# A change to a kernel

A Trainium2 kernel in Tile for eight cores. Each change is traced through the code before it is run; then its result is given, and at the end why.

## The inputs

From the reference program:

~~~python
kernel_name = 'mk_conv_preact_d1_conv_nchw256_54c41c'
~~~

The reference program's inputs, by name, type and shape, before any split over the cores:

~~~text
x: bfloat16 [64, 256, 28, 28]
L0_conv_M: bfloat16 [256, 256, 3, 3]
L0_conv_Z: bfloat16 [8, 256, 256, 3, 3]
L0_conv_alpha: bfloat16 [256, 1, 1]
L0_conv_rv: bfloat16 [1, 8]
~~~

## The kernel

This version passes the check below.

~~~python
import ml_dtypes
import numpy as np
from concourse import mybir
from concourse.libnrt import PhysicalAddress, logical_to_physical_core_id
from concourse.replica_groups import get_dma_mask_from_physical
CORES = ("core_a", "core_b", "hbm")
BF = mybir.dt.bfloat16
F32 = mybir.dt.float32
F16 = mybir.dt.float16
ALU = mybir.AluOpType
ACT = mybir.ActivationFunctionType
AX = mybir.AxisListType
GROUPS = [list(range(8))]
SLOTS = 12
GROUP, LAG = 6, 3
ROUNDS = 32
CREDITS = -(-(ROUNDS - SLOTS) // GROUP)
Q = 392
NI = 8
HW = 784
T = 14
W = 28
ORDER = (0, 3, 1, 2)
def input_shard_spec():
    return {
        "x": (CORES, None, None, None),
        "L0_conv_M": (CORES, None, None, None),
        "L0_conv_Z": (None, CORES, None, None, None),
    }
def _tables():
    p = np.arange(96)[:, None]
    c = np.zeros((96, 41), np.float32)
    c[:, 0:32] = p % 32 == np.arange(32)
    c[:, 32:40] = p // 32 == np.arange(8) % 3
    c[64:96, 40] = 1.0
    p = np.arange(128)[:, None]
    g = np.where(p // 8 == np.arange(128) // 8, -1.0, 0.0)
    return c, g.astype(ml_dtypes.bfloat16)
def kernel(tc, ins, outs):
    nc = tc.nc
    x, M, Z = ins["x"], ins["L0_conv_M"], ins["L0_conv_Z"]
    alpha, rv = ins["L0_conv_alpha"], ins["L0_conv_rv"]
    out = outs[0]
    tab_d, neg_d = (nc.inline_tensor(t, name=f"table{k}") for k, t in enumerate(_tables()))
    from contextlib import ExitStack
    with ExitStack() as st:
        const = st.enter_context(tc.sbuf_pool(name="const", bufs=1))
        upool = st.enter_context(tc.sbuf_pool(name="u", bufs=3))
        rpool = st.enter_context(tc.sbuf_pool(name="r", bufs=2))
        tmp = st.enter_context(tc.sbuf_pool(name="tmp", bufs=2))
        opool = st.enter_context(tc.sbuf_pool(name="o", bufs=3))
        psum = st.enter_context(tc.psum_pool(name="ps", bufs=4))
        zt = [const.tile([96, 3, 1152], BF, name=f"zt{ic}") for ic in range(2)]
        xt = [const.tile([128, 2, HW], BF, name=f"x{i}") for i in range(NI)]
        tab = const.tile([96, 41], F32, name="tab")
        neg32 = const.tile([128, 128], F32, name="neg32")
        neg = const.tile([128, 128], BF, name="neg")
        rvb = const.tile([96, 8], BF, name="rvb")
        pk = const.tile([96, 9], F32, name="pk")
        coef = const.tile([96, 3], F32, name="coef")
        rsel = const.tile([96, 3, 32], BF, name="rsel")
        al_b = const.tile([128, 2], BF, name="al_b")
        al = const.tile([128, 2], F32, name="al")
        nal = const.tile([128, 2], F32, name="nal")
        zero = const.tile([128, 512], BF, name="zero")
        gate = const.tile([1, 2], BF, name="gate")
        sg0 = const.tile([128, 1], BF, name="sg0")
        PAIRS = ((0, 3), (1, 2))
        g1 = [const.tile([128, 32, 3], BF, name=f"g1_{ic}") for ic in range(2)]
        gsum = [const.tile([128, 32, 3], BF, name=f"gsum{ic}") for ic in range(2)]
        wmine = [[const.tile([128, 32, 6], BF, name=f"wm{ic}{k}") for k in range(2)] for ic in range(2)]
        wall = [[const.tile([128, 256, 6], BF, name=f"wall{ic}{k}") for k in range(2)] for ic in range(2)]
        slots = [const.tile([128, 7, Q], BF, name=f"slot{k}")
                 for k in range(SLOTS)]
        zf = Z.rearrange("k o i a b -> (k o) (i a b)")
        mf = M.rearrange("o i a b -> o (i a b)")
        def load_x(eng, i):
            eng.dma_start(xt[i][:], x[i].rearrange("(h p) a b -> p h (a b)", p=128))
        st.enter_context(tc.manual_schedule())
        nc.vector.memset(zero[:], 0.0)
        nc.scalar.dma_start(tab[:], tab_d[:])
        for ic in range(2):
            cols = slice(ic * 1152, ic * 1152 + 1152)
            nc.sync.dma_start(zt[ic][:, 0:2, :], zf[0:192, cols].rearrange("(g p) f -> p g f", p=96))
            if ic == 0:
                nc.sync.dma_start(rvb[:], rv[0:1, :].to_broadcast([96, 8]))
            nc.sync.dma_start(zt[ic][0:64, 2, :], zf[192:256, cols])
            nc.sync.dma_start(zt[ic][64:96, 2, :], mf[:, cols])
        nc.sync.dma_start(neg[:], neg_d[:])
        for ic in range(2):
            nc.sync.dma_start(xt[0][:, ic, :], x[0, 128 * ic:128 * ic + 128].rearrange("p a b -> p (a b)"))
        load_x(nc.sync, 1)
        with nc.allow_non_contiguous_dma(reason="two values per partition"):
            nc.sync.dma_start(al_b[:], alpha.rearrange("(h p) a b -> p (h a b)", p=128))
        cc = st.enter_context(tc.collective(
            replica_groups=GROUPS, shared_outs=[w[:] for half in wall for w in half] + [s[:] for s in slots],
            sems=4 + SLOTS + CREDITS))
        nc.scalar.activation(sg0[:], zero[:, 0:1], ACT.Sign)
        warm = psum.tile([128, 512], F32, name="warm", tag="A")
        def keep_warm(n):
            for _ in range(n):
                nc.tensor.matmul(warm[:], zero[:, 0:128], zero[:], start=True, stop=True)
        keep_warm(8)
        nc.vector.tensor_copy(pk[:, 8:9], tab[:, 40:41])
        nc.vector.tensor_tensor(pk[:, 0:8], rvb[:], tab[:, 32:40], op=ALU.mult)
        nc.vector.tensor_reduce(coef[:], pk[:].rearrange("p (g b) -> p g b", b=3), axis=AX.X, op=ALU.add)
        nc.vector.tensor_tensor(rsel[:], tab[:, 0:32].unsqueeze(1).to_broadcast([96, 3, 32]),
                                coef[:].unsqueeze(2).to_broadcast([96, 3, 32]), op=ALU.mult)
        nc.gpsimd.tensor_copy(neg32[:], neg[:])
        def weight_banks():
            return {ky: psum.tile([128, 512], F32, name=f"wps{ky}", tag="B") for ky in (0, 2, 1)}
        def weight_sums(ic, wps, groups):
            for g in groups:
                for ky in (0, 2, 1):
                    for kx in range(3):
                        nc.tensor.matmul(
                            wps[ky][:, kx * 32:kx * 32 + 32],
                            zt[ic][:, g, 3 * ky + kx::9],
                            rsel[:, g, :],
                            start=(g == 0 and kx == 0), stop=(g == 2 and kx == 2), skip_group_check=True,
                        )
        def weight_signs(ic, wps):
            for ky, dst in ((0, wmine[ic][0][:, :, 0:3]), (2, wmine[ic][0][:, :, 3:6]), (1, g1[ic][:])):
                nc.scalar.activation(
                    dst.rearrange("p j k -> p k j"),
                    wps[ky][:, 0:96].rearrange("p (k j) -> p k j", j=32), ACT.Sign)
        def weight_transform(ic):
            (m0, m1) = (w[:] for w in wmine[ic])
            nc.vector.tensor_tensor(gsum[ic][:], m0[:, :, 0:3], m0[:, :, 3:6], op=ALU.add)
            nc.vector.tensor_tensor(gsum[ic][:], gsum[ic][:], g1[ic][:], op=ALU.add)
            nc.vector.tensor_scalar(m1[:, :, 0:3], gsum[ic][:], 0.5, None, op0=ALU.mult)
            nc.vector.tensor_tensor(m1[:, :, 3:6], m1[:, :, 0:3], g1[ic][:], op=ALU.subtract)
        def gather(ic, k):
            sem = cc.sems[2 * ic + k]
            inc = cc.remote_dma_broadcast_einops(
                wall[ic][k][:].rearrange("p (r j) c -> p r (j c)", r=8),
                wmine[ic][k][:].rearrange("p j c -> p (j c)"),
                remote_sem=sem, repeat="R p f -> S p R f")
            cc.wait_inc(sem, inc, acquire=[wall[ic][k][:]])
        def sums_on_pe(i, ic):
            mps = psum.tile([128, 112], F32, name="mps", tag="A")
            for c in range(7):
                nc.tensor.matmul(mps[:], neg[:], xt[i][:, ic, c * 112:c * 112 + 112],
                                 start=(c == 0), stop=(c == 6))
            return mps
        def reduced(nsum, ic, mps):
            nc.vector.tensor_reduce(nsum[:, ic:ic + 1], mps[:], axis=AX.X, op=ALU.add)
        def sums_on_act(i, ic, part):
            junk = rpool.tile([128, HW], BF, name="junk", tag="junk")
            nc.scalar.activation(junk[:], xt[i][:, ic, :], ACT.Copy, accum_out=part[:, ic:ic + 1])
        def signs(i, r, nsum, ic, rows=slice(0, 28)):
            px = slice(W * rows.start, W * rows.stop)
            nc.scalar.activation(r[:, ic, px], xt[i][:, ic, px], ACT.Sign,
                                 bias=nsum[:, ic:ic + 1], scale=float(8 * HW))
        def new_r():
            return rpool.tile([128, 2, HW], BF, name="r")
        def new_u():
            return upool.tile([128, 2, 4, T, W], BF, name="u")
        def transform(r, u, pos, c=slice(0, 2), t0=0, t1=T):
            rr = r[:].rearrange("p c (t e w) -> p c t e w", t=T, e=2)
            ev, od = rr[:, c, :, 0, :], rr[:, c, :, 1, :]
            if pos == 0:
                a = max(t0, 1)
                nc.vector.tensor_tensor(u[:, c, 0, a:t1], od[:, :, a - 1:t1 - 1], od[:, :, a:t1], op=ALU.subtract)
                if t0 == 0:
                    nc.vector.tensor_scalar(u[:, c, 0, 0], od[:, :, 0], -1.0, None, op0=ALU.mult)
            elif pos == 3:
                b = min(t1, T - 1)
                nc.vector.tensor_tensor(u[:, c, 3, t0:b], ev[:, :, t0 + 1:b + 1], ev[:, :, t0:b], op=ALU.subtract)
                if t1 == T:
                    nc.vector.tensor_scalar(u[:, c, 3, T - 1], ev[:, :, T - 1], -1.0, None, op0=ALU.mult)
            else:
                nc.vector.tensor_tensor(u[:, c, pos, t0:t1], od[:, :, t0:t1], ev[:, :, t0:t1],
                                        op=ALU.add if pos == 1 else ALU.subtract)
        spans = {1: (slice(0, W), slice(0, W)), 0: (slice(1, W), slice(0, W - 1)),
                 2: (slice(0, W - 1), slice(1, W))}
        def banks(own=False):
            pa, pb = psum.tile([128, 2, 256], F32, name="pa", tag="A"), psum.tile([128, 2, 256], F32, name="pb", tag="B")
            return pa, pb, psum.tile([128, 2, 256], F32, name="pc", tag="B") if own else pb
        def matmuls(step, u, acc, pos, ic, start, stop):
            i, oh, t0, m = step
            pair, k = next((p, p.index(pos)) for p in PAIRS if pos in p)
            out_rows = acc[{1: 0, 2: 0, 0: 1, 3: 2}[pos]][:, k, 0:m * W].rearrange("p (t w) -> p t w", t=m)
            for n, kx in enumerate((1, 0, 2)):
                so, si = spans[kx]
                nc.tensor.matmul(
                    out_rows[:, :, so],
                    wall[ic][pair == (1, 2)][:, 128 * oh:128 * oh + 128, 3 * k + kx],
                    u[:, ic, pos, t0:t0 + m, si],
                    start=start and n == 0, stop=stop and n == 2, skip_group_check=True,
                )
        def conv(step, u, acc, part=None):
            for pos in (1, 2, 0, 3):
                if part is not None and pos == 3:
                    nc.tensor.matmul(acc[1][:, 0, 200:200 + part.shape[1]], neg32[:], part[:], start=True, stop=True)
                for ic in range(2):
                    matmuls(step, u, acc, pos, ic, ic == 0, ic == 1)
        def nsum_of(s, n):
            nsum = const.tile([128, n], F32, name=f"nsum{s}")
            nc.scalar.copy(nsum[:], acc[s][1][:, 0, 200:200 + n])
            return nsum
        def output(step, acc, quick, first):
            i, oh, t0, m = step
            pa, pb, pc = acc
            f = m * W
            ot = opool.tile([128, Q], BF, name="ot")
            x_px = xt[i][:, oh, 2 * W * t0:2 * W * t0 + 2 * f]
            x_rows = x_px.rearrange("p (t e w) -> p e t w", t=m, e=2)
            ot_rows = ot[:, 0:2 * f].rearrange("p (t e w) -> p e t w", t=m, e=2)
            t2 = tmp.tile([128, 7, 2, W], F32, name="t2")
            def add(o, p, scale, rest):
                nc.vector.scalar_tensor_tensor(
                    o, p[:, 0:f].rearrange("p (t w) -> p t w", t=m), scale[:, oh:oh + 1], rest, op0=ALU.mult, op1=ALU.add)
            if first:
                for k in range(2):
                    add(t2[:, 0:m, k], (pb, pc)[k][:, k], al, x_rows[:, k])
                for k in range(2):
                    add(t2[:, 0:m, k], pa[:, 0], al, t2[:, 0:m, k])
                for k in range(2):
                    add(ot_rows[:, k], pa[:, 1], (al, nal)[k], t2[:, 0:m, k])
                return ot
            c12 = tmp.tile([128, 2, 196], F16, name="c12")
            nc.scalar.copy(c12[:, :, 0:f], pa[:, :, 0:f])
            sd = tmp.tile([128, 2, 196], F16, name="sd")
            nc.vector.tensor_tensor(sd[:, 0, 0:f], c12[:, 0, 0:f], c12[:, 1, 0:f], op=ALU.add)
            nc.vector.tensor_tensor(sd[:, 1, 0:f], c12[:, 0, 0:f], c12[:, 1, 0:f], op=ALU.subtract)
            sd_rows = sd[:, :, 0:f].rearrange("p e (t w) -> p e t w", t=m)
            pb_rows = pb[:, :, 0:f].rearrange("p e (t w) -> p e t w", t=m)
            if quick:
                for k in range(2):
                    add(t2[:, 0:m, k], sd[:, k], al, x_rows[:, k])
                for k in range(2):
                    add(ot_rows[:, k], (pb, pc)[k][:, k], al, t2[:, 0:m, k])
                return ot
            nc.vector.tensor_tensor(t2[:, 0:m].rearrange("p t e w -> p e t w"), pb_rows, sd_rows, op=ALU.add)
            nc.vector.scalar_tensor_tensor(
                ot[:, 0:2 * f], t2[:, 0:m].rearrange("p t e w -> p (t e w)"), al[:, oh:oh + 1],
                x_px, op0=ALU.mult, op1=ALU.add)
            return ot
        o5 = out.rearrange("(r i) (h p) a b -> i h p r (a b)", r=8, p=128)
        credits, rounds = [], []
        def deliver(step, ot):
            i, oh, t0, m = step
            n = len(rounds)
            rounds.append(None)
            slot = slots[n % SLOTS]
            f = 2 * W * m
            px = slice(2 * W * t0, 2 * W * t0 + f)
            g, first = divmod(n - SLOTS, GROUP)
            if g >= 0 and first == 0:
                cc.wait_inc(cc.sems[4 + SLOTS + g], credits[g], block_collective=True)
            for arm in tc.SwitchCoreId([mybir.EngineType.Pool, mybir.EngineType.SP], n=256):
                rank = arm.logical % 8
                root = arm.logical - rank
                def phys(r):
                    return logical_to_physical_core_id(root + r, arm.node_id_4, trn_type="TRN2")
                mask = [get_dma_mask_from_physical(phys(r), phys(0)) for r in range(8)]
                if rank:
                    dpa = PhysicalAddress.from_phys(phys(0), node_id=arm.node_id_4)
                    cc.remote_dma(slot[:, rank - 1, 0:f], ot[:, 0:f], remote_sem=cc.sems[4 + n % SLOTS],
                                  pid=dpa.pnc, routing_id=dpa.rid, dma_engine_mask=mask[rank])
                    if 0 < n < 4:
                        nc.sync.dma_start(gate[:], ot[0:1, 0:2])
                        load_x(nc.sync, 4 + n)
                else:
                    if n == 0:
                        for k in range(5, NI):
                            load_x(nc.sync, k)
                    nc.sync.dma_start(o5[i, oh, :, 0, px], ot[:, 0:f])
                    cc.wait_inc(cc.sems[4 + n % SLOTS], sum(bin(m).count("1") for m in mask[1:]), acquire=[slot[:]])
                    nc.sync.dma_start(o5[i, oh, :, 1:8, px], slot[:, :, 0:f])
            g, left = divmod(n - LAG - GROUP + 1, GROUP)
            if left == 0 and 0 <= g < CREDITS:
                free = [slots[k % SLOTS][:] for k in range(GROUP * g, GROUP * g + GROUP)]
                credit = cc.remote_sem_update_broadcast(cc.sems[4 + SLOTS + g], release=free)
                credits.append(credit.ins.remote_sem_inc())
        steps = [(i, oh, t0, 7) for i in range(NI) for t0 in (0, 7) for oh in range(2)]
        acc, rs, us, parts, nsums = {}, {}, {}, {}, {}
        def start(s):
            acc[s] = banks(i_of(s) == NI - 1)
            conv(steps[s], us[steps[s][0]], acc[s], parts.get(s))
        i_of = lambda s: steps[s][0]
        def finish(s):
            deliver(steps[s], output(steps[s], acc[s], i_of(s) == NI - 1, s < 2))
        before, behind = {}, {}
        total_at = {}
        def at(table, s, *what):
            table.setdefault(s, []).append(what)
        batches = {(2,): (3, 1), (3,): (6, 3), (4, 5): (10, 6), (6, 7): (18, 14)}
        batch_of = {}
        for batch, (total, first) in batches.items():
            total_at[batch] = total
            for k, j in enumerate(batch):
                batch_of[j] = batch
                for ic in range(2):
                    at(before, first + 2 * k + ic, "sum", j, ic)
                    at(behind, max(4 * j - 8, total) + ic, "sign", j, ic)
                for k4, pos in enumerate((1, 2, 0, 3)):
                    at(behind, 4 + (k4 + 1) // 2 if j == 2 else 4 * j - 5 + k4, "u", j, pos)
        sums = {}
        def prepare(what, j, k):
            if what == "sum":
                batch = batch_of[j]
                if (j, k) == (batch[0], 0):
                    sums[batch] = tmp.tile([128, 2 * len(batch)], F32, name="part")
                    parts[total_at[batch]] = sums[batch]
                sums_on_act(j, k, sums[batch][:, 2 * batch.index(j):])
            elif what == "sign":
                if k == 0:
                    rs[j] = new_r()
                signs(j, rs[j], nsums[j], k)
            else:
                if j not in us:
                    us[j] = new_u()
                transform(rs[j], us[j], k)
        rs[0], us[0], rs[1], us[1] = new_r(), new_u(), new_r(), new_u()
        n0, n1 = (const.tile([128, 2], F32, name=f"n{i}") for i in range(2))
        wps = weight_banks()
        weight_sums(0, wps, range(3))
        weight_signs(0, wps)
        gather(0, 0)
        weight_transform(0)
        gather(0, 1)
        wps = weight_banks()
        weight_sums(1, wps, range(2))
        m0 = []
        for ic in range(2):
            keep_warm(1)
            m0.append(sums_on_pe(0, ic))
        weight_sums(1, wps, (2,))
        for ic in range(2):
            reduced(n0, ic, m0[ic])
            signs(0, rs[0], n0, ic, slice(0, 16))
        weight_signs(1, wps)
        gather(1, 0)
        for ic in range(2):
            for pos in ORDER:
                transform(rs[0], us[0], pos, slice(ic, ic + 1), 0, 7)
            if ic == 0:
                weight_transform(1)
                gather(1, 1)
        m1 = [sums_on_pe(1, ic) for ic in range(2)]
        for ic in range(2):
            signs(0, rs[0], n0, ic, slice(16, 28))
        nc.sync.dma_start(gate[:], wmine[1][1][0:1, 0, 4:6])
        for i in (2, 3, 4):
            load_x(nc.sync, i)
        acc[0], acc[1] = banks(), banks()
        for ic in range(2):
            for pair in PAIRS:
                for s in range(2):
                    for pos in pair:
                        matmuls(steps[s], us[0], acc[s], pos, ic, ic == 0 and pos == pair[0], ic == 1 and pos == pair[1])
        for ic in range(2):
            reduced(n1, ic, m1[ic])
            signs(1, rs[1], n1, ic)
        for s in range(len(steps)):
            for one in before.get(s, ()):
                prepare(*one)
            if s == 0:
                for pos in ORDER:
                    transform(rs[0], us[0], pos, t0=7)
                nc.vector.tensor_copy(al[:], al_b[:])
                nc.vector.tensor_scalar(nal[:], al_b[:], -1.0, None, op0=ALU.mult)
            if 1 < s + 1 < len(steps):
                start(s + 1)
            for batch, at_step in total_at.items():
                if at_step == s:
                    nsum = nsum_of(s, 2 * len(batch))
                    for k, j in enumerate(batch):
                        nsums[j] = nsum[:, 2 * k:2 * k + 2]
            finish(s)
            if s in (0, 1):
                for pos in (1, 2) if s == 0 else (0, 3):
                    transform(rs[1], us[1], pos)
            for one in behind.get(s, ()):
                prepare(*one)
~~~

## The check

Each version is built for the chip and then run in the instruction-level simulator with its race detector on. The run must end, and the outputs must be finite and agree with the reference within bounds. A version can fail by a data race, a semaphore race, a deadlock, NaN or inf, wrong values, a read of memory that it has not written, or a refusal by the build. The simulator fills memory that was never written with NaN and refuses most reads of bytes that still belong to an earlier tile. Tile gives a tile its slot at its first write; tiles of one tag take their slots in the order in which the code first writes them, while other ready work may be reordered; a deadlock over slots is found when the kernel is built. The race detector takes semaphore waits and drains, with what follows from them, as order. Queue order serves between TensorE's matmuls and transposes, except in the row-tile case below; on another engine it does not order a compute instruction's write after an earlier compute instruction's read, whatever the distance. It also counts as data races, when nothing orders them, two engines on one PSUM bank and 32-partition quadrant, reads included; two matmuls from different row tiles of one tiling mode into one bank and quadrant; and two Pool instructions in which different Q7 cores both read or both write the same 16 partitions, the cores being counted from each operand's start partition. A wait on an engine's compute instruction covers its earlier compute instructions. Most reads of SBUF or PSUM bytes last written under another tensor's name are refused, padding included.

## Change 1, to the kernel above

~~~diff
--- before.py
+++ after.py
@@ -175,12 +175,15 @@
         spans = {1: (slice(0, W), slice(0, W)), 0: (slice(1, W), slice(0, W - 1)),
                  2: (slice(0, W - 1), slice(1, W))}
         def banks(own=False):
-            pa, pb = psum.tile([128, 2, 256], F32, name="pa", tag="A"), psum.tile([128, 2, 256], F32, name="pb", tag="B")
-            return pa, pb, psum.tile([128, 2, 256], F32, name="pc", tag="B") if own else pb
+            p1, p0 = psum.tile([128, 2, 256], F32, name="p1", tag="A"), psum.tile([128, 2, 256], F32, name="p0", tag="B")
+            if not own:
+                return p0, p1, p1, p0
+            p2, p3 = psum.tile([128, 2, 256], F32, name="p2", tag="A"), psum.tile([128, 2, 256], F32, name="p3", tag="B")
+            return p0, p1, p2, p3
         def matmuls(step, u, acc, pos, ic, start, stop):
             i, oh, t0, m = step
             pair, k = next((p, p.index(pos)) for p in PAIRS if pos in p)
-            out_rows = acc[{1: 0, 2: 0, 0: 1, 3: 2}[pos]][:, k, 0:m * W].rearrange("p (t w) -> p t w", t=m)
+            out_rows = acc[pos][:, k, 0:m * W].rearrange("p (t w) -> p t w", t=m)
             for n, kx in enumerate((1, 0, 2)):
                 so, si = spans[kx]
                 nc.tensor.matmul(
@@ -192,32 +195,35 @@
         def conv(step, u, acc, part=None):
             for pos in (1, 2, 0, 3):
                 if part is not None and pos == 3:
-                    nc.tensor.matmul(acc[1][:, 0, 200:200 + part.shape[1]], neg32[:], part[:], start=True, stop=True)
+                    nc.tensor.matmul(acc[0][:, 0, 200:200 + part.shape[1]], neg32[:], part[:], start=True, stop=True)
                 for ic in range(2):
                     matmuls(step, u, acc, pos, ic, ic == 0, ic == 1)
         def nsum_of(s, n):
             nsum = const.tile([128, n], F32, name=f"nsum{s}")
-            nc.scalar.copy(nsum[:], acc[s][1][:, 0, 200:200 + n])
+            nc.scalar.copy(nsum[:], acc[s][0][:, 0, 200:200 + n])
             return nsum
-        def output(step, acc, quick, first):
+        def output(step, acc, order):
             i, oh, t0, m = step
-            pa, pb, pc = acc
+            pa, pb = acc[1], acc[0]
             f = m * W
             ot = opool.tile([128, Q], BF, name="ot")
             x_px = xt[i][:, oh, 2 * W * t0:2 * W * t0 + 2 * f]
             x_rows = x_px.rearrange("p (t e w) -> p e t w", t=m, e=2)
             ot_rows = ot[:, 0:2 * f].rearrange("p (t e w) -> p e t w", t=m, e=2)
             t2 = tmp.tile([128, 7, 2, W], F32, name="t2")
-            def add(o, p, scale, rest):
-                nc.vector.scalar_tensor_tensor(
-                    o, p[:, 0:f].rearrange("p (t w) -> p t w", t=m), scale[:, oh:oh + 1], rest, op0=ALU.mult, op1=ALU.add)
-            if first:
-                for k in range(2):
-                    add(t2[:, 0:m, k], (pb, pc)[k][:, k], al, x_rows[:, k])
-                for k in range(2):
-                    add(t2[:, 0:m, k], pa[:, 0], al, t2[:, 0:m, k])
-                for k in range(2):
-                    add(ot_rows[:, k], pa[:, 1], (al, nal)[k], t2[:, 0:m, k])
+            def add(o, pos, scale, rest):
+                p = acc[pos][:, pos in (2, 3), 0:f].rearrange("p (t w) -> p t w", t=m)
+                nc.vector.scalar_tensor_tensor(o, p, scale[:, oh:oh + 1], rest, op0=ALU.mult, op1=ALU.add)
+            if order is not None:
+                terms = [(pos, k, nal if (pos, k) == (2, 1) else al) for pos in order
+                         for k in {0: (0,), 3: (1,)}.get(pos, (0, 1))]
+                rest = [x_rows[:, 0], x_rows[:, 1]]
+                left = [3, 3]
+                for pos, k, scale in terms:
+                    left[k] -= 1
+                    o = t2[:, 0:m, k] if left[k] else ot_rows[:, k]
+                    add(o, pos, scale, rest[k])
+                    rest[k] = o
                 return ot
             c12 = tmp.tile([128, 2, 196], F16, name="c12")
             nc.scalar.copy(c12[:, :, 0:f], pa[:, :, 0:f])
@@ -226,12 +232,6 @@
             nc.vector.tensor_tensor(sd[:, 1, 0:f], c12[:, 0, 0:f], c12[:, 1, 0:f], op=ALU.subtract)
             sd_rows = sd[:, :, 0:f].rearrange("p e (t w) -> p e t w", t=m)
             pb_rows = pb[:, :, 0:f].rearrange("p e (t w) -> p e t w", t=m)
-            if quick:
-                for k in range(2):
-                    add(t2[:, 0:m, k], sd[:, k], al, x_rows[:, k])
-                for k in range(2):
-                    add(ot_rows[:, k], (pb, pc)[k][:, k], al, t2[:, 0:m, k])
-                return ot
             nc.vector.tensor_tensor(t2[:, 0:m].rearrange("p t e w -> p e t w"), pb_rows, sd_rows, op=ALU.add)
             nc.vector.scalar_tensor_tensor(
                 ot[:, 0:2 * f], t2[:, 0:m].rearrange("p t e w -> p (t e w)"), al[:, oh:oh + 1],
@@ -281,7 +281,7 @@
             conv(steps[s], us[steps[s][0]], acc[s], parts.get(s))
         i_of = lambda s: steps[s][0]
         def finish(s):
-            deliver(steps[s], output(steps[s], acc[s], i_of(s) == NI - 1, s < 2))
+            deliver(steps[s], output(steps[s], acc[s], (0, 3, 1, 2) if s < 2 else (1, 2, 0, 3) if i == NI - 1 else None))
         before, behind = {}, {}
         total_at = {}
         def at(table, s, *what):
~~~

### Trace

1. The hunks in order.
 - `banks`: tag A gives `p1`, tag B gives `p0`. With `own`, a second A tile `p2` and a second B tile `p3` are added. The tuple is now indexed by position.
 - `matmuls`: the destination becomes `acc[pos]`; the half is still `k`.
 - `conv` and `nsum_of`: the statistics columns 200 and up move from `acc[1]` to `acc[0]`.
 - `output`: the parameters `quick, first` become `order`; `pa, pb = acc[1], acc[0]`; there is a new `add` and a new term loop.
 - The `quick` block is deleted.
 - `finish`: the order is chosen by `s < 2`, then by `i == NI - 1`.

2. Mapping for ordinary steps. `PAIRS = ((0, 3), (1, 2))` gives k = 0, 0, 1, 1 for pos 0, 1, 2, 3. Without `own`, `return p0, p1, p1, p0` sends pos 1 to `p1[:,0]`, pos 2 to `p1[:,1]`, pos 0 to `p0[:,0]` and pos 3 to `p0[:,1]`. The old code sent pos 1 and 2 to `pa` (tag A) and pos 0 and 3 to `pb` (tag B). Banks, halves and tags are therefore the same, with `p1` in the part of `pa` and `p0` in that of `pb`.

3. Do the statistics columns still agree? `conv` writes `acc[0][:, 0, 200:200 + part.shape[1]]`, which is `p0`, and `nsum_of` reads `acc[s][0][:, 0, 200:200 + n]`, the same tile. Position 0 covers only columns 0 to 195 (7*28 = 196). The steps that carry a part are 3, 6, 10 and 18, none with `own`. The matmul sits between the pos 0 and pos 3 groups. Its `start=True` clears bits of the bank but not data, as the Trainium skill's PSUM page states, and pos 0 is already complete. This closes.

4. Steps 0 and 1 use order (0, 3, 1, 2). The terms are (0,0,al), (3,1,al), (1,0,al), (1,1,al), (2,0,al), (2,1,nal).
 - `left = [3, 3]`: row parity 0 receives positions 0, 1, 2, so its first two results go to `t2[:, 0:m, 0]` and its third to `ot_rows[:, 0]`. Parity 1 receives 3, 1, 2 likewise, with -alpha on position 2.
 - The sums are x + al(m0+m1+m2) and x + al(m1-m2+m3), as in the old `first` branch.
 - `acc[pos][:, pos in (2, 3), 0:f]` uses a Python bool, an int of value 0 or 1, for the half. It gives half 1 for pos 2 and 3, in agreement with `k`.
 - Each instruction has one PSUM tensor input, plus an SBUF scalar and an SBUF tensor, which respects the limit of one PSUM tensor input.
 - `al` and `nal` are written at s = 0 before `finish(0)`. This closes.

5. Slots under `own`. `start(s)` still calls `banks(i_of(s) == NI - 1)`, so steps 28 to 31 each make two A and two B tiles. The pool has `bufs=4` per tag, eight 2 KiB banks in all.
 - At s = 27, `start(28)` comes before `finish(27)`. Live A tiles are p1 of 27 and p1, p2 of 28, so three.
 - At s = 28, `start(29)` precedes `finish(28)`. Live A tiles are at most p1, p2 of 28 and p1, p2 of 29, so at most four.
 - At s = 29, `start(30)` comes after `finish(28)`, in which the last readers of step 28 were issued. B counts the same way.
 - First writes go p1, p2, p0, p3 within a step. No wait turns back on a later instruction, so no deadlock over slots arises.

6. Which order does `finish` pass for step 28? The line is `(0, 3, 1, 2) if s < 2 else (1, 2, 0, 3) if i == NI - 1 else None`. `finish(s)` has only the parameter `s`, so `i` is free and is taken from `kernel`. The old line used `i_of(s)`.
 - Which assignments to `i` exist in the kernel's scope? Comprehensions and the `n0, n1` generator keep theirs local, and `load_x`, `deliver`, `matmuls` and `output` bind their own.
 - `for i in (2, 3, 4): load_x(nc.sync, i)`, ahead of the first matmul steps, is an assignment in `kernel` itself. It leaves i = 4. The main loop uses `s`, and its inner loops use `one`, `pos`, `batch`, `at_step`, `k` and `j`.
 - So there is no NameError. `i == NI - 1` is 4 == 7, false at every step, and `order` is None for every s from 2 to 31.

7. Trips with None. At s = 2, `pa = acc[1]` is `p1` with pos 1 and 2, and `pb = acc[0]` is `p0` with pos 0 and 3. `c12`, `sd`, `t2` and `ot` come out as in the old general path. A middle trip, s = 14, is the same. Up to s = 27 all is consistent.

8. Step 28, i = 7, with `own`: `return p0, p1, p2, p3`.
 - Position 1 writes `p1[:, 0, 0:196]`. Position 2 writes `p2[:, 1, 0:196]`, position 0 `p0[:, 0, 0:196]`, position 3 `p3[:, 1, 0:196]`.
 - `output` takes the general path: `nc.scalar.copy(c12[:, :, 0:f], pa[:, :, 0:f])` reads both halves of `p1`, that is fp32 columns 0 to 195 and 256 to 451.
 - Does anything write columns 256 to 451 of this `p1`? Its only writers are the three kx matmuls per ic of position 1, with k = 0. Nothing writes half 1.
 - Clearing flags do not help: `start=True` clears the bits of the bank, not the data.
 - The slot was used by earlier A tiles, such as an ordinary step's `p1` whose half 1 held position 2. The bytes therefore still belong to another tile, and a read of them is refused.

9. The same happens in `pb_rows = pb[:, :, 0:f]`: half 1 of `p0` is unwritten, since position 3 went to `p3`. `p2` and `p3` are never read at all in steps 28 to 31. Had the reads been allowed, image 7 would hold wrong values, but the refusal comes first.

10. Does anything fail earlier? Between PE and ACT on `p1`, Tile's tracking orders the copy after the matmuls that write the tile. The semaphore code in `deliver` is untouched: 32 rounds, the same credits. No SBUF tile is added, and removal of `quick` takes no wait with it.

11. Weighing: the fault of step 8 is certain on every schedule, because the name `i` has the value 4 whatever the order. The first bad access is the ScalarE copy into `c12` at step 28, from half 1 of `p1`. The forecast is a refused read of bytes left by an earlier tile. The bool index of step 4 is only a builder uncertainty and ranks below it.

Verdict before the run: it reads memory that it has not written, or goes out of bounds (chance of passing: 3 in 100).

### Result

The version read memory that it had not written, or went out of bounds.

~~~text
concourse.bass_interp.WorkerFailure: Worker process crashed during simulation: 2 (exit code 1), 3 (exit code 1), 4 (exit code 1), 5 (exit code 1), 6 (exit code 1), 7 (exit code 1), 8 (exit code 1)
Worker 2 raised RuntimeError: Attempt to read data for psum tensor p1_11535 (id: 68) accessed memory that's potentially conflicting with
- p1_10102 (line 178, id: 60)
(The other workers' errors are in this exception's `raised`, and on stderr.)
~~~

## Trying a fix

Steps 6 and 8 found it: `finish` tests the leftover `i`, 4. `p1_11535` (id 68) is an own step's bank whose unwritten half 1 `c12` reads; `p1_10102` (line 178, id 60) is an earlier tile in that slot. The test needs `i_of(s)`, which also protects `p0`.

~~~diff
--- before.py
+++ after.py
@@ -282,5 +282,5 @@
         i_of = lambda s: steps[s][0]
         def finish(s):
-            deliver(steps[s], output(steps[s], acc[s], (0, 3, 1, 2) if s < 2 else (1, 2, 0, 3) if i == NI - 1 else None))
+            deliver(steps[s], output(steps[s], acc[s], (0, 3, 1, 2) if s < 2 else (1, 2, 0, 3) if i_of(s) == NI - 1 else None))
         before, behind = {}, {}
         total_at = {}
~~~

Steps 28 to 31 now take the term loop, which reads only the written half of each of the four banks. Row 0 sums positions 0, 1, 2 and row 1 sums 1, minus 2, 3, each result staying in fp32 until `ot`. Two A and two B tiles per step, with two steps live, fill four slots per tag exactly. Remaining risk: a fault in these last steps that the crash hid. It looks small. Chance of passing: 93 in 100.

The patched version passed the check.

The patched version passed with the term order chosen for image 7; it was not run on a chip. The patch cures the fault: steps 28 to 31 no longer read half 1 of `p1` or `p0`. It adds no order and gives up nothing of the change, since the four banks and the new order stay. The code shows no other place to mend.

## Why change 1 failed

The rule is the check's: most reads of bytes last written under another tensor's name are refused. Before the change the same test, `i_of(s) == NI - 1`, chose both the banks in `start` and the reader in `finish`, so the layout and its reader could not part.

A chip would be harmed too (not run): by the code the general path takes stale sums for positions 2 and 3 and never reads `p2` or `p3`, so image 7 comes out wrong.

The trace in hindsight. Step 6 decided it: `i` is free in `finish` and holds 4. Step 8 then named the tile and the copy, and the message bears out `p1` against an earlier `p1`.

Step 5's "First writes go p1, p2, p0, p3 within a step" holds: the steps with `own` all use `conv`, with positions (1, 2, 0, 3). Step 10, which finds nothing that fails earlier, is consistent with the result.

The patched version settles the doubt over the bool index of step 4 for the simulator, and its pass agrees with the four tiles per tag of step 5 and the moved statistics columns of step 3. Step 9's second fault, half 1 of `p0`, is absent from the patched version, since order (1, 2, 0, 3) skips `pb_rows`.

To carry over. When a condition inside a nested function is rewritten from a helper call to a bare name, find where that name is bound and what value it holds at call time, and check that the choice of tiles and the choice of reader still use the same condition.
